# A change to a kernel

A Trainium2 kernel in raw Bass. Each change is traced through the code before it is run; then its result is given, and at the end why.

## The inputs

The reference program's inputs, by name, type and shape:

~~~text
x: float32 [4, 128, 512]
ctx_768: float32 [4, 2048, 384]
mask_BxS_bf1: bool [4, 128]
mask_BxS2_bf1: bool [4, 2048]
L0_xattn_Wq: float32 [512, 128]
L0_xattn_Wk: float32 [384, 128]
L0_xattn_Wv: float32 [384, 512]
L0_xattn_W_film_in: float32 [512, 1024]
L0_xattn_b_film_in: float32 [1024]
L0_xattn_W_film_out: float32 [512, 1024]
L0_xattn_b_film_out: float32 [1024]
L0_xattn_g_norm_in: float32 [512]
L0_xattn_b_norm_in: float32 [512]
L0_xattn_g_norm_out: float32 [512]
L0_xattn_b_norm_out: float32 [512]
L0_xattn_g_ffn: float32 [512]
L0_xattn_b_ffn: float32 [512]
L0_xattn_W1: float32 [512, 2048]
L0_xattn_b1: float32 [2048]
L0_xattn_W2: float32 [2048, 512]
L0_xattn_b2: float32 [512]
L0_xattn_log_dt: float32 [512]
L0_xattn_A_re: float32 [512, 64]
L0_xattn_A_im: float32 [512, 64]
L0_xattn_C_re: float32 [512, 64]
L0_xattn_C_im: float32 [512, 64]
L0_xattn_D_skip: float32 [512]
L0_xattn_mod_gate: float32 []
L0_attn_Wq: float32 [512, 512]
L0_attn_Wk: float32 [512, 512]
L0_attn_Wv: float32 [512, 512]
L0_attn_Wo: float32 [512, 512]
L0_ffn_gate_w: float32 [16, 512]
L0_ffn_w1: float32 [16, 512, 1024]
L0_ffn_w2: float32 [16, 1024, 512]
~~~

## The kernel

This version passes the check below. Parts that the changes do not touch are left out, as marked.

~~~python
import math
from contextlib import ExitStack
import numpy as np
import concourse.bass as bass
from concourse import mybir
P = 128
B, T, D = 4, 128, 512
G, DV = 2048, 384
XH, DH = 4, 32
TOPK = 32
NCH = 32
NST = 64
HID = 4 * D
NH = 16
E, F, CAP = 16, 1024, 80
KD = D // P
KV = DV // P
GC, GT = G // 512, G // P
NT = B * XH
LA, LB = 8, 16
SCALE = 1.0 / math.sqrt(DH)
EPS = 1e-5
MASKED = -1.0e30
TAKEN = -3.0e38
ROUND = float(1.5 * 2 ** 23)
TWO_PI = 6.283185
NSLOT = E * CAP
NROW = NSLOT + 2 * B * T
NXC = NSLOT // P
NPAIR, ROWS, TAIL = E // 2, 64, CAP - 64
FIRST = 2 * CAP + TAIL
XCH = [1] + [min((2 * CAP * (m + 1) + TAIL - 1) // P + 1, NXC) for m in range(1, NPAIR)] + [NXC]
GRP = [3 + 3 * m + XCH[m] - XCH[0] for m in range(NPAIR + 1)]
UP = [max(2 * m - 1, 0) for m in range(NPAIR)]
DOWN = [min(2 * m + 2, 2 * NPAIR - 1) for m in range(NPAIR)]
NPH, NSC = NT // 2, 5
VECS = ("b2", "g_out", "b_out")
PROJ = [("v", 0), ("v", 1), ("v", 2), ("q", 0), ("k", 0), ("v", 3)] + [(a, u) for u in range(1, 4) for a in "qk"]
PROJ_BANK = [6, 7, 6, 7, 6, 7, 6, 7, 6, 7, 6, 7]
CONST = {}
# ... lines 41 to 46 left out
NCONST = _at
NEAR = CONST["fxa"][0]
def shape_constants():
    c = np.zeros((P, NCONST), np.float32)
    def put(name, a):
        at, w = CONST[name]
        c[:, at:at + w] = a
# ... lines 54 to 85 left out
def sums_until(i):
    return 3 * (i // XH) + max(i % XH, 1)
def build(nc, I, out, xrows, yrows, kdram):
    fp32, bf16, u32, u8 = mybir.dt.float32, mybir.dt.bfloat16, mybir.dt.uint32, mybir.dt.uint8
    ALU, ACT, AX = mybir.AluOpType, mybir.ActivationFunctionType, mybir.AxisListType
    ctx = ExitStack()
    with ctx:
        def sb(name, shape, dt=fp32):
            return ctx.enter_context(nc.sbuf_tensor(name, shape, dt))
        class Sems(dict):
            def __missing__(self, name):
                self[name] = ctx.enter_context(nc.semaphore(name))
                return self[name]
        S_ = Sems()
        X = sb("X", [P, B, D])
        XT = sb("XT", [P, B, D])
        TT = sb("TT", [P, KD, D])
        QT = sb("QT", [P, B * T])
        CST = sb("CST", [P, NCONST])
        KA = sb("KA", [P, D])
        KP = sb("KP", [P, D])
        KB = sb("KB", [P, D])
        WQ = sb("WQ", [P, KD, P])
        WK = sb("WK", [P, KV, P])
        CCT = sb("CCT", [P, KV, B * T])
        CC = sb("CC", [P, DV])
        MU8 = sb("MU8", [P, G], u8)
        MROW = sb("MROW", [P, G], bf16)
        ONEB = sb("ONEB", [P, P], bf16)
        V32 = sb("V32", [P, 4, TOPK])
        FL = sb("FL", [P, 4])
        FQ = sb("FQ", [32, 4])
        SELB = sb("SELB", [P, B], bf16)
        FT = sb("FT", [32, 32])
        FTT = sb("FTT", [32, 32])
        FM = sb("FM", [1, 1], u32)
        EV = sb("EV", [P, TOPK])
        SM = sb("SM", [P, 4, 4])
        BN = sb("BN", [P, B, 6])
        MV = sb("MV", [P, B, 2])
        VE = sb("VE", [P, B])
        RS = sb("RS", [P, B])
        TM8 = sb("TM8", [P, B], u8)
        TM = sb("TM", [P, B])
        MG = sb("MG", [P, 1])
        DSK = sb("DSK", [P, KD])
        B1 = sb("B1", [P, HID // P])
        GFF = sb("GFF", [P, KD])
        BFF = sb("BFF", [P, KD])
# ... lines 135 to 138 left out
        PR = sb("PR", [P, B, E])
# ... lines 140 to 142 left out
        OH = sb("OH", [P, B, 2, E])
        PICK = sb("PICK", [P, B, E], bf16)
        TRIB = sb("TRIB", [P, P], bf16)
        RT = sb("RT", [P, B, E])
        RF = sb("RF", [P, B, E])
        R2 = sb("R2", [P, B, 2])
        SL = sb("SL", [P, B, 2])
        SLU = sb("SLU", [P, B, 2], u32)
        WT2 = sb("WT2", [P, B, 2])
        WS = sb("WS", [P, B, 4])
        EV3 = sb("EV3", [P, 1])
        GWT = sb("GWT", [P, KD, E])
        SCU = sb("SCU", [P, B, 2], u32)
        SC2 = sb("SC2", [P, B, 2])
        OKW = sb("OKW", [P, B, 2])
        LW = sb("LW", [P, B, 2])
        LS = sb("LS", [P, B, 2])
        IDB = sb("IDB", [P, P], bf16)
        CMB = sb("CMB", [P, P], bf16)
        WM = sb("WM", [P, 4, B])
        AR_W = 37888
        AR = sb("AR", [P, AR_W])
        def at(off, *shape):
            n = int(np.prod(shape))
            assert off + n <= AR_W
            v = AR[:, off:off + n]
            if len(shape) == 2:
                v = v.rearrange("p (a b) -> p a b", b=shape[1])
            elif len(shape) == 3:
                v = v.rearrange("p (a b c) -> p a b c", b=shape[1], c=shape[2])
            return v
        CTX = at(0, GT, DV)
        CXT = [at(6144, KV, 512), at(7680, KV, 512), at(0, KV, 512), at(1536, KV, 512)]
        KT = [at(9216, G), at(11264, G)]
        SC = [at(13312 + 2048 * n, G) for n in range(NSC)]
        W = [at(23552, G), X[:, :, :].rearrange("p b d -> p (b d)")]
        DS = TT[:, :, :].rearrange("p k d -> p (k d)")
        AT = at(25600, GT, P)
        XW = at(25600, G)
        ABC = at(25600, 4, D)
        SA = [at(31744 + 512 * n, D) for n in range(4)] + [CCT[:, n, :] for n in range(3)] \
            + [TT[:, n, :] for n in range(3)] + [at(31744 + 512 * n, D) for n in range(2)]
        ZT = at(27648, LB, P)
        MGN = at(29696, LB, P)
        PM = at(31744, P, LA)
        PW = at(32768, P, LA)
        AL, UT, A1, A2 = (at(33792 + 512 * n, D) for n in range(4))
        ZA = at(35840, P, LA)
        MA = at(36864, P, LA)
        KRAW = QT[:, :].rearrange("p (a b) -> p a b", b=P)
        KTD, DTE, RDEN = KA, KA, KP
        CAND = [KA[:, n * 256:(n + 1) * 256].rearrange("p (a b) -> p a b", b=8) for n in range(2)]
        RD = KP[:, :].rearrange("p (a b) -> p a b", b=LB)
        GRPS = P // 16
        GD = KB[:, :]
        WV = at(11264, KV, D)
        WFI = [at(6144 + 2 * D * k, 2 * D) for k in range(KD)]
        WFO = [at(o, 2 * D) for o in (19456, 20480, 13312, 14336)]
        G_IN, B_IN = at(10240, D), at(10752, D)
        BFI, BFO = at(29696, 2, D), at(30720, 2, D)
        CTT, XL = at(15360, KD, B * T), at(17408, B, D)
        U, US = [at(35840 + 512 * n, D) for n in range(4)], at(35328, D)
        GEL = at(0, HID // P, B * T)
        VEC = {n: at(11264 + 512 * k, D) for k, n in enumerate(VECS)}
        W1 = at(21504, KD, HID)
        W2 = at(29696, HID // P, D)
        WTR = at(21504, 4, KD, D)
        QA, KS, VA = at(29696, KD, B * T), at(31744, KD, B * T), at(33792, B, D)
        PB = at(35840, 4, B * T)
        PBT = at(13824, 4, B * T)
        ARC, AO = at(9728, B * T), at(19456, KD, B * T)
        ZRO = at(5632, D)
        XG = at(15872, NXC, D)
        XET = at(8192, KD, NSLOT + TAIL)
        EW = [at(0, 2, KD * F), at(29696, 2, KD * F), at(21504, 2, KD * F)]
        EW1 = [w.rearrange("p a (k n) -> p a k n", k=KD) for w in EW]
        EW2 = [w.rearrange("p a (k n) -> p a k n", k=F // P) for w in EW]
        GA = at(15872, B, 2, D)
        H, HTL = CCT[:, 0:2, :].rearrange("p a b -> p (a b)"), CCT[:, 2, :]
        HT = TT[:, 0:2, :].rearrange("p a (b c) -> p (a b) c", c=P)
        HTT = TT[:, 2, :].rearrange("p (a b) -> p a b", b=P)
        YT = [TT[:, 3, 0:256], TT[:, 3, 256:512]]
        Y = [XT[:, 0, :], XT[:, 1, :]]
        OWM, OWT = XT[:, 2, :], [XT[:, 3, :], KA[:, :]]
        OHF = at(13824, B, FIRST)
        OHM = KP[:, :].rearrange("p (a b) -> p a b", b=P)
        OHT = [v[:, :].rearrange("p (a b) -> p a b", b=P) for v in (KB, QT)]
        def c(name, rows=P):
            o, w = CONST[name]
            return CST[0:rows, o:o + w]
        ident = c("ident")
        PS = ctx.enter_context(nc.psum_tensor("PS", [P, 8, 512], fp32))
        block = ctx.enter_context(nc.Block())
        class Chain:
            def __init__(self, eng, name):
                self.eng, self.sem, self.n = eng, S_[name], 0
            def __call__(self, ins):
                self.n += 1
                ins.then_inc(self.sem, 1)
                self.eng.wait_ge(self.sem, self.n)
        @block.sync
        def _(eng):
            def load(dst, src, sem):
                eng.dma_start(dst, src).then_inc(S_[sem], 16)
            ctxv = I["ctx"].rearrange("b (j p) d -> b p j d", p=P)
            cxtv = I["ctxT"].rearrange("b (j p) g -> b p j g", p=P)
            def load_ctxT(n):
                b, k = divmod(n, GC)
                load(CXT[n if n < 4 else n % 2], cxtv[b, :, :, k * 512:k * 512 + 512],
                     f"ld_cxt{n if n < 4 else n % 2}")
            def load_ctx(b):
                for k in range(GC):
                    load(CTX[:, 4 * k:4 * k + 4, :], ctxv[b, :, 4 * k:4 * k + 4, :], f"ld_ctx{k}")
# ... lines 256 to 333 left out
            def load_half(s):
                for x in range(2):
                    if s in UP:
                        load(EW1[s % 3][:, x, :, :], w1v[2 * UP.index(s) + x], f"ld_e{s % 3}")
                    else:
                        load(EW2[s % 3][:, x, :, :], w2v[2 * DOWN.index(s) + x], f"ld_e{s % 3}")
# ... lines 340 to 351 left out
            for s in range(3, 2 * NPAIR):
                if s - 3 in UP:
                    eng.wait_ge(S_["m1_ps"], UP.index(s - 3) + 1)
                else:
                    eng.wait_ge(S_["m2_ps"], DOWN.index(s - 3) + 1)
                load_half(s)
            for b in range(B):
# ... lines 359 to 362 left out
        def _(eng):
            link = Chain(eng, "pool_chain")
            def rstd(n, lo=0, hi=B):
                eng.wait_ge(S_["var"], n)
                eng.tensor_tensor(RS[:, lo:hi], VE[:, lo:hi], c("mhalf")[:, lo:hi], ALU.pow).then_inc(S_["rstd"], 1)
# ... lines 368 to 385 left out
            def fractions(q):
                eng.wait_ge(S_["whole"], q + 1)
                eng.tensor_tensor(ZA, ZA, MA, ALU.subtract).then_inc(S_["frac"], 1)
                for half in (slice(0, LB // 2), slice(LB // 2, LB)):
                    last = eng.tensor_tensor(ZT[:, half, :], ZT[:, half, :], MGN[:, half, :], ALU.subtract)
                last.then_inc(S_["frac"], 1)
            def magnitudes(q):
                eng.wait_ge(S_["trig"], 2 * q + 1)
                eng.tensor_tensor(PM, ZA, MA, ALU.mult).then_inc(S_["pm"], 1)
                eng.wait_ge(S_["pm"], q + 1)
                for lo, hi in ((0, NST), (NST, 0)):
                    eng.dma_start(PW[hi:hi + NST], PM[lo:lo + NST]).then_inc(S_["swap"], 16)
                eng.wait_ge(S_["trig"], 2 * q + 2)
                eng.tensor_tensor(ZT[:, 0:LB // 2, :], ZT[:, 0:LB // 2, :], MGN[:, 0:LB // 2, :], ALU.mult)
                eng.tensor_tensor(ZT[:, LB // 2:LB, :], ZT[:, LB // 2:LB, :], MGN[:, LB // 2:LB, :], ALU.mult)\
                   .then_inc(S_["steps"], 1)
            def powers(q):
                eng.wait_ge(S_["swap"], 32 * (q + 1))
                a1, a2 = (v[:, q * P:(q + 1) * P].unsqueeze(2).broadcast_to([P, P, LA]) for v in (A1, A2))
                link(eng.tensor_tensor(PM, PM, a1, ALU.mult))
                link(eng.tensor_tensor(PW, PW, a2, ALU.mult))
                eng.tensor_tensor(PM, PM, PW, ALU.subtract).then_inc(S_["powers"], 1)
            def gains(b):
                eng.wait_ge(S_["xn"], b + 1)
                link(eng.tensor_tensor(XL[:, b, :], XL[:, b, :], G_IN, ALU.mult))
                eng.tensor_tensor(XL[:, b, :], XL[:, b, :], B_IN, ALU.add).then_inc(S_["xlg"], 1)
# ... lines 412 to 493 left out
            eng.wait_ge(S_["xg_ps"], NXC - 1)
            eng.wait_ge(S_["st_y0"], 16 * 6 * (NPAIR // 2))
            eng.wait_ge(S_["st_y1"], 16 * 6 * (NPAIR // 2 - 1))
            for b in range(B):
                for k in range(2):
                    eng.indirect_dma_start(GA[:, b, k, :], None, yrows, bass.IndirectOffsetOnAxis(
                        ap=SLU[:, b, k:k + 1], axis=0)).then_inc(S_[f"ld_g{b}"], 16)
        @block.scalar
        def _(eng):
            link = Chain(eng, "act_chain")
            def columns(b, bank, ps, done):
                eng.wait_ge(S_[ps], b + 1)
                eng.activation(TT[:, :, b * T:(b + 1) * T], PS[:, bank, :].rearrange("p (a b) -> p a b", b=T),
                               ACT.Copy).then_inc(S_[done], 1)
            def context_keys(b, chunks):
                for k in chunks:
                    n = GC * b + k
                    eng.wait_ge(S_["kt_ps"], n + 1)
                    if k == 0 and b >= 2:
                        eng.wait_ge(S_["s_ps"], 2 * GC * (b - 1))
                    eng.activation(KT[b % 2][:, k * 512:(k + 1) * 512], PS[:, 4 + n % 2, :], ACT.Copy)\
                       .then_inc(S_["kt_sb"], 1)
            def scores(m, chunks):
                for k in chunks:
                    n = GC * m + k
                    eng.wait_ge(S_["s_ps"], n + 1)
                    for j in range(2):
                        i = 2 * m + j
                        if k == 0 and i >= NSC:
                            eng.wait_ge(S_["masked"], i - NSC + 1)
                        eng.activation(SC[i % NSC][:, k * 512:(k + 1) * 512], PS[:, 2 * (k % 2) + j, :], ACT.Copy)\
                           .then_inc(S_["s_sb"], 1)
            def exponentials(m):
                eng.wait_ge(S_["topk"], m + 1)
                pair = [(i, V32[:, i % 4, :], SM[:, i % 4, :]) for i in (2 * m, 2 * m + 1)]
                for i, v, a in pair:
                    link(eng.activation(a[:, 0:1], v[:, 0:1], ACT.Copy, scale=-SCALE))
                for i, v, a in pair:
                    link(eng.activation(EV[:, :], v, ACT.Exp, bias=a[:, 0:1], scale=SCALE, accum_out=a[:, 1:2]))
# ... lines 533 to 541 left out
            def attended_rows(b, part):
                for k in part:
                    eng.wait_ge(S_["at_ps"], 4 * b + k + 1)
                    if b and k == 0:
                        eng.wait_ge(S_["cc_ps"], b)
                    eng.activation(AT[:, 4 * k:4 * k + 4, :], PS[:, 5 + k % 2, :]
                                   .rearrange("p (a b) -> p a b", b=P), ACT.Copy).then_inc(S_["at_sb"], 1)
            def attended(b):
                eng.wait_ge(S_["cc_ps"], b + 1)
                eng.activation(CC[:, :], PS[:, 6, 0:DV], ACT.Copy, scale=TM[:, b:b + 1]).then_inc(S_["cc_sb"], 1)
                eng.wait_ge(S_["cct_ps"], b + 1)
                eng.activation(CCT[:, :, b * T:(b + 1) * T], PS[:, 6, 0:DV].rearrange("p (a b) -> p a b", b=P),
                               ACT.Copy).then_inc(S_["cct_sb"], 1)
            def lag_turns(q):
                ut = UT[:, q * P:(q + 1) * P]
                if q:
                    eng.wait_ge(S_["g_ps"], q)
                for k in range(LA):
                    eng.activation(ZA[:, :, k], ut, ACT.Identity, bias=c("off1"), scale=float(LB * k))
            def step_turns(q):
                ut = UT[:, q * P:(q + 1) * P]
                for k in range(LB):
                    last = eng.activation(ZT[:, k, :], ut, ACT.Identity, bias=c("off1"), scale=float(k))
                last.then_inc(S_["turn"], 1)
            def powers(q):
                al = AL[:, q * P:(q + 1) * P]
                eng.wait_ge(S_["frac"], 2 * q + 2)
                link(eng.activation(ZA, ZA, ACT.Sin, scale=TWO_PI))
                link(eng.activation(ZT, ZT, ACT.Sin, scale=TWO_PI))
                eng.preload_act_table_set("natural_log_exp_and_others")
                for k in range(LA):
                    last = eng.activation(MA[:, :, k], al, ACT.Exp, scale=float(LB * k))
                last.then_inc(S_["trig"], 1)
                for k in range(LB):
                    last = eng.activation(MGN[:, k, :], al, ACT.Exp, scale=float(k))
                last.then_inc(S_["trig"], 1)
            def text_columns(b, bank):
                eng.wait_ge(S_["tr_ps"], b + 1)
                eng.activation(TT[:, :, b * T:(b + 1) * T], PS[:, bank, :].rearrange("p (a b) -> p a b", b=T),
                               ACT.Copy).then_inc(S_["tr_sb"], 1)
            eng.wait_ge(S_["ld_x"], 16)
            eng.dma_start(DTE[:, :], I["log_dt"].partition_broadcast(P)).then_inc(S_["ld_dt"], 16)
# ... lines 584 to 591 left out
            eng.wait_ge(S_["q_ps"], 1)
            eng.activation(QT[:, 0:T], PS[:, 6, 0:T], ACT.Copy).then_inc(S_["q_sb"], 1)
            eng.wait_ge(S_["ut"], 1)
            lag_turns(0)
# ... lines 596 to 606 left out
            for m in range(NPH + 1):
# ... lines 608 to 628 left out
                else:
# ... lines 630 to 636 left out
                    if m == 0:
                        for b in range(1, B):
                            text_columns(b, (5, 7)[b % 2])
                        eng.wait_ge(S_["q_ps"], 2)
                        eng.activation(QT[:, T:B * T], PS[:, 6, T:B * T], ACT.Copy).then_inc(S_["q_sb"], 1)
                    if m == 2:
                        eng.wait_ge(S_["ld_small"], 16 * 7)
                        link(eng.activation(TM[:, :], TM8[:, :], ACT.Copy))
                    if 2 <= q < 4:
                        attended(q - 2)
# ... lines 647 to 650 left out
            for k in range(KD):
                eng.wait_ge(S_["ct_ps"], k + 1)
                eng.activation(CTT[:, k, 0:3 * T], PS[:, k, 0:3 * T], ACT.Copy, scale=MG[:, 0:1])\
                   .then_inc(S_["ct_sb"], 1)
            eng.wait_ge(S_["ld_bf"], 32)
            for v in (BFI, BFO):
                eng.activation(v[:, 0, :], v[:, 0, :], ACT.Identity, bias=c("one"), scale=MG[:, 0:1])\
                   .then_inc(S_["gate"], 1)
                eng.activation(v[:, 1, :], v[:, 1, :], ACT.Copy, scale=MG[:, 0:1]).then_inc(S_["gate"], 1)
            attended_rows(3, range(4))
            attended(3)
            eng.wait_ge(S_["kt2_ps"], 1)
            eng.activation(KTD[:, :], PS[:, 5, :], ACT.Copy).then_inc(S_["ktd"], 1)
            eng.wait_ge(S_["ct_ps"], KD + 1)
            eng.activation(CTT[:, :, 3 * T:B * T], PS[:, 0, :].rearrange("p (a b) -> p a b", b=T),
                           ACT.Copy, scale=MG[:, 0:1]).then_inc(S_["ct_sb"], 1)
            eng.wait_ge(S_["spec_ps"], 1)
            for dst, bank in ((KA, 4), (KP, 5), (KB, 7)):
                eng.activation(dst[:, :], PS[:, bank, :], ACT.Copy).then_inc(S_["spec"], 1)
            def ffn_columns(b):
                eng.wait_ge(S_["th_ps"], b + 1)
                for k in range(KD):
                    last = eng.activation(TT[:, k, b * T:(b + 1) * T], PS[:, 5, k * P:(k + 1) * P], ACT.Identity,
                                          bias=BFF[:, k:k + 1], scale=GFF[:, k:k + 1])
                last.then_inc(S_["th_sb"], 1)
# ... lines 676 to 684 left out
            def projected(n):
                a, u = PROJ[n]
                dst = {"q": QA, "k": KS, "v": VA}[a]
                eng.wait_ge(S_["qkv_ps"], n + 1)
                eng.activation(dst[:, u, :], PS[:, PROJ_BANK[n], :], ACT.Copy).then_inc(S_["qkv_sb"], 1)
            def exponents(u):
                for j in range(4):
                    eng.wait_ge(S_["a_shift"], 4 * u + j + 1)
                    eng.activation(PB[:, j, :], PB[:, j, :], ACT.Exp, scale=SCALE).then_inc(S_["a_exp"], 1)
            def row_reciprocals(u):
                eng.wait_ge(S_["av_ps"], u + 1)
                if u:
                    eng.wait_ge(S_["ao_sb"], u)
                link(eng.activation(ARC, PS[:, 7, :], ACT.Ln))
                eng.activation(ARC, ARC, ACT.Exp, scale=-1.0).then_inc(S_["a_rec"], 1)
            def weights(u, part):
                for j in part:
                    eng.wait_ge(S_["pt_ps"], 4 * u + j + 1)
                    if u and j == 0:
                        eng.wait_ge(S_["av_ps"], u)
                    eng.activation(PBT[:, j, :], PS[:, 4 + j % 2, :], ACT.Copy).then_inc(S_["pt_sb"], 1)
            for n in range(3):
                projected(n)
# ... lines 708 to 728 left out
            eng.wait_ge(S_["lg_ps"], 1)
            eng.activation(PR[:, 0:3, :], PS[:, 6, 0:3 * E].rearrange("p (a b) -> p a b", b=E), ACT.Sigmoid)\
               .then_inc(S_["probs"], 1)
            eng.wait_ge(S_["lg_ps"], 2)
            eng.activation(PR[:, 3, :], PS[:, 7, 0:E], ACT.Sigmoid).then_inc(S_["probs"], 1)
            for j in range(2):
                eng.wait_ge(S_["first_ps"], j + 1)
                eng.activation(XET[:, 2 * j:2 * j + 2, 0:FIRST], PS[:, j, 0:2 * FIRST]
                               .rearrange("p (a b) -> p a b", b=FIRST), ACT.Copy).then_inc(S_["first_sb"], 1)
            def pair_gelu(m):
                eng.wait_ge(S_["m1_ps"], m + 1)
                if m:
                    eng.wait_ge(S_["ht_ps"], 3 * m)
                eng.activation(H[:, 0:512], PS[:, 4, :], ACT.Gelu).then_inc(S_["h_sb"], 1)
                eng.activation(H[:, 512:1024], PS[:, 5, :], ACT.Gelu).then_inc(S_["h_sb"], 1)
                eng.activation(HTL, PS[:, 6, :], ACT.Gelu).then_inc(S_["h_sb"], 1)
            pair_gelu(0)
            for m in range(NPAIR):
                if m + 1 < NPAIR:
                    pair_gelu(m + 1)
                y, yt, st = Y[m % 2], YT[m % 2], f"st_y{m % 2}"
                eng.wait_ge(S_["m2_ps"], m + 1)
                if m >= 2:
                    eng.wait_ge(S_[st], 16 * 6 * (m // 2))
                eng.activation(y, PS[:, m % 2, :], ACT.Copy).then_inc(S_["y_sb"], 1)
                eng.activation(yt, PS[:, 2, 0:256], ACT.Copy).then_inc(S_["y_sb"], 1)
                if m + 1 < NPAIR:
                    eng.wait_ge(S_["y_sb"], 2 * (m + 1))
                    for x in range(2):
                        r = (2 * m + x) * CAP
                        eng.dma_start(yrows[r:r + ROWS, :], y[ROWS * x:ROWS * x + ROWS, :]).then_inc(S_[st], 16)
                        for n in range(2):
                            q = ROWS * x + 32 * n
                            eng.dma_start(yrows[r + ROWS:r + CAP, 256 * n:256 * n + 256], yt[q:q + TAIL, :])\
                               .then_inc(S_[st], 16)
        @block.vector
        def _(eng):
            link = Chain(eng, "dve_chain")
            exact_link = Chain(eng, "exact_chain")
            count = [0]
            def stats(src, b):
                count[0] += 1
                link(eng.bn_stats(out=BN[:, b, :], in_=src[:, b, :]))
                link(eng.bn_aggr(out=MV[:, b, :], in_=BN[:, b, :]))
                eng.tensor_scalar(VE[:, b:b + 1], MV[:, b, 1:2], EPS, None, ALU.add).then_inc(S_["var"], 1)
                return count[0]
            def normal(src, b, n, gain=None, bias=None, done=None):
                eng.wait_ge(S_["rstd"], n)
                last = eng.tensor_scalar(XL[:, b, :], src[:, b, :], MV[:, b, 0:1], RS[:, b:b + 1],
                                         ALU.subtract, ALU.mult)
                if gain is not None:
                    link(last)
                    link(eng.tensor_tensor(XL[:, b, :], XL[:, b, :], gain, ALU.mult))
                    last = eng.tensor_tensor(XL[:, b, :], XL[:, b, :], bias, ALU.add)
                if done:
                    last.then_inc(S_[done], 1)
                else:
                    link(last)
            def exact(i):
                s, v = SC[i % NSC], V32[:, i % 4, :]
                n0 = exact_link.n
                for r in range(TOPK // 8):
                    src = s if r == 0 else XW
                    exact_link(eng.max(v[:, 8 * r:8 * r + 8], src))
                    exact_link(eng.match_replace(out=XW, in_to_replace=v[:, 8 * r:8 * r + 8], in_values=src,
                                                 imm_value=TAKEN))
                exact_link(eng.tensor_scalar(XW, XW, TAKEN, None, ALU.is_equal))
                exact_link(eng.tensor_scalar(XW, XW, -TAKEN, TAKEN, ALU.mult, ALU.add))
                exact_link(eng.tensor_tensor(s, s, XW, ALU.add))
                return exact_link.n - n0
            def chunk_maxima(i):
                s, per = SC[i % NSC], 512 * NCH // G
                for k in range(GC):
                    eng.wait_ge(S_["s_sb"], 2 * (GC * (i // 2) + k) + i % 2 + 1)
                    for n in range(per * k, per * (k + 1)):
                        last = eng.max(CAND[0][:, n, :], s[:, n * G // NCH:(n + 1) * G // NCH])
                link(last)
# ... lines 806 to 836 left out
            def masked(i):
                eng.wait_ge(S_["e_done"], i + 1)
                eng.scalar_tensor_tensor(out=W[i % 2], in0=SC[i % NSC], in1=W[i % 2],
                                         scalar=V32[:, i % 4, TOPK - 1:TOPK],
                                         op0=ALU.is_ge, op1=ALU.mult).then_inc(S_["masked"], 1)
            def whole(q):
                eng.wait_ge(S_["turn"], q + 1)
                link(eng.tensor_scalar(MA, ZA, ROUND, -ROUND, ALU.add, ALU.add))
                eng.tensor_scalar(MGN, ZT, ROUND, -ROUND, ALU.add, ALU.add).then_inc(S_["whole"], 1)
            def diagonal(q):
                eng.wait_ge(S_["g_ps"], q + 1)
                m = c("diag").unsqueeze(1).broadcast_to([P, P, 4])
                link(eng.tensor_tensor(GD.rearrange("p (a b) -> p a b", b=4),
                                       PS[:, 7, :].rearrange("p (a b) -> p a b", b=4), m, ALU.mult))
                eng.reduce_sum(RD[:, GRPS * q:GRPS * (q + 1), :],
                               GD.rearrange("p (a b c) -> p a b c", b=LB, c=4), AX.X).then_inc(S_["diag"], 1)
# ... lines 853 to 910 left out
            def modulate(b):
                xl = XL[:, b, :]
                eng.wait_ge(S_["xlg"], b + 1)
                eng.wait_ge(S_["fi_ps"], b + 1)
                link(tt(US, PS[:, 0, :], BFI[:, 0, :], add))
                link(tt(xl, xl, US, mul))
                link(tt(xl, PS[:, 1, :], xl, add))
                tt(xl, xl, BFI[:, 1, :], add).then_inc(S_["x2"], 1)
            def last_powers():
                eng.wait_ge(S_["swap"], 32 * 4)
                a1, a2 = (v[:, 3 * P:4 * P].unsqueeze(2).broadcast_to([P, P, LA]) for v in (A1, A2))
                link(tt(PM, PM, a1, mul))
                link(tt(PW, PW, a2, mul))
                tt(PM, PM, PW, sub).then_inc(S_["powers"], 1)
# ... lines 925 to 964 left out
            def shift(u):
                for j in range(4):
                    n = 4 * u + j
                    s = PS[:, j, :].rearrange("p (a b) -> p a b", b=T)
                    eng.wait_ge(S_["as_ps"], n + 1)
                    link(eng.reduce_max(WM[:, j, :], s, AX.X))
                    if u:
                        eng.wait_ge(S_["pt_ps"], n - 3)
                    tt(PB[:, j, :].rearrange("p (a b) -> p a b", b=T), s,
                       WM[:, j, :].unsqueeze(2).broadcast_to([P, B, T]), sub).then_inc(S_["a_shift"], 1)
# ... lines 975 to 988 left out
            for b in range(B):
# ... lines 990 to 992 left out
                if b >= 2:
                    r = slice(0, 3) if b == 2 else slice(3, B)
                    n = r.stop - r.start
                    link(eng.tensor_copy(I8F[:, r, :], I8[:, r, 0:2]))
# ... lines 997 to 1002 left out
            link(eng.scalar_tensor_tensor(out=RT[:, :, :], in0=PS[:, 6, 0:B * E].rearrange("p (a b) -> p a b", b=E),
                                          scalar=1.0, in1=PICK[:, :, :], op0=add, op1=mul))
            for x, lo, w in ((0, 0, CAP), (1, CAP, CAP), (2, 2 * CAP, TAIL)):
                tt(OHF[:, :, lo:lo + w], c("slot")[:, 1:w + 1].unsqueeze(1).broadcast_to([P, B, w]),
                   RT[:, :, x:x + 1].broadcast_to([P, B, w]), ALU.is_equal).then_inc(S_["ohf"], 1)
            for k in range(2):
                link(tt(RF[:, :, :], RT[:, :, :], OH[:, :, k, :], mul))
                link(eng.reduce_sum(R2[:, :, k], RF[:, :, :], AX.X))
            link(ts(OKW[:, :, :], R2[:, :, :], float(CAP + 1), None, ALU.is_lt))
            spare = c("spare").rearrange("p (a b) -> p a b", b=2)
            link(eng.scalar_tensor_tensor(out=SL[:, :, :], in0=I8F[:, :, :], scalar=float(CAP), in1=R2[:, :, :],
                                          op0=mul, op1=add))
            link(eng.scalar_tensor_tensor(out=SC2[:, :, :], in0=SL[:, :, :], scalar=-1.0, in1=spare, op0=add, op1=sub))
            link(tt(SC2[:, :, :], SC2[:, :, :], OKW[:, :, :], mul))
            link(tt(SC2[:, :, :], SC2[:, :, :], spare, add))
            eng.tensor_copy(SCU[:, :, :], SC2[:, :, :]).then_inc(S_["slots"], 1)
            link(ts(SL[:, :, :], SL[:, :, :], -1.0, float(NSLOT - 2 * CAP - 1), add, ALU.min))
            eng.tensor_copy(SLU[:, :, :], SL[:, :, :]).then_inc(S_["gslots"], 1)
            link(tt(WS[:, :, 0], V8[:, :, 0], V8[:, :, 1], add))
# ... lines 1022 to 1032 left out
            for b in range(B):
                for x in range(2):
                    rank, w = RT[:, b, E - 2 + x:E - 1 + x], LS[:, b, x:x + 1]
                    link(ts(OHM[:, b, ROWS * x:ROWS * x + ROWS], c("slot")[:, 1:ROWS + 1], rank, w, ALU.is_equal, mul))
                    for n in range(2):
                        q = ROWS * x + 32 * n
                        link(ts(OHT[n][:, b, q:q + TAIL], c("slot")[:, ROWS + 1:CAP + 1], rank, w, ALU.is_equal, mul))
            link(eng.memset(XET[:, :, NSLOT:NSLOT + TAIL], 0.0))
            eng.memset(EV3[:, :], 0.0).then_inc(S_["ohl"], 1)
            def row_columns(n, g):
                lo = max(n * P, FIRST)
                eng.wait_ge(S_["xg_ps"], n)
                eng.tensor_copy(XET[:, :, lo:(n + 1) * P], PS[:, (3, 7)[g % 2], :]
                                .rearrange("p (a b) -> p a b", b=P)[:, :, lo - n * P:P]).then_inc(S_["tg_sb"], 1)
# ... lines 1047 to 1066 left out
        def _(eng):
            mm = eng.matmul
            def tr(dst, src, rows=P, **kw):
                return eng.transpose(dst, src, c("ident", rows)[:, 0:rows])
            def text_columns(b, bank):
                eng.wait_ge(S_["xt"], b + 1)
                for k in range(KD):
                    last = tr(PS[:, bank, k * P:(k + 1) * P], XT[:, b, k * P:(k + 1) * P])
                last.then_inc(S_["tr_ps"], 1)
            def queries(lo, hi):
                eng.wait_ge(S_["tr_sb"], hi)
                for k in range(KD):
                    last = mm(PS[:, 6, lo * T:hi * T], WQ[:, k, :], TT[:, k, lo * T:hi * T],
                              start=k == 0, stop=k == KD - 1)
                last.then_inc(S_["q_ps"], 1)
            def columns(b, bank, xl, done):
                eng.wait_ge(S_["xl"], xl + b + 1)
                for k in range(KD):
                    last = tr(PS[:, bank, k * P:(k + 1) * P], XL[:, b, k * P:(k + 1) * P])
                last.then_inc(S_[done], 1)
            def context_keys(b, chunks):
                for k in chunks:
                    n = GC * b + k
                    slot = n if n < 4 else n % 2
                    eng.wait_ge(S_[f"ld_cxt{slot}"], 16 * (n // 2 if n >= 4 else 1) if slot < 2 else 16)
                    if n >= 2:
                        eng.wait_ge(S_["kt_sb"], n - 1)
                    for j in range(KV):
                        last = mm(PS[:, 4 + n % 2, :], WK[:, j, :], CXT[slot][:, j, :],
                                  start=j == 0, stop=j == KV - 1)
                    last.then_inc(S_["kt_ps"], 1)
# ... lines 1098 to 1115 left out
            def attended_rows(b, part):
                eng.wait_ge(S_["added"], 3 * (b + 1))
                eng.wait_ge(S_["kt_sb"], GC * min(b + 3, B))
                eng.wait_ge(S_["cct_sb"], b)
                for k in part:
                    if k >= 2:
                        eng.wait_ge(S_["at_sb"], 4 * b + k - 1)
                    for g in range(4):
                        n = 4 * k + g
                        last = tr(PS[:, 5 + k % 2, g * P:(g + 1) * P], DS[:, n * P:(n + 1) * P])
                    last.then_inc(S_["at_ps"], 1)
            def context_rows(b):
                eng.wait_ge(S_["at_sb"], 4 * (b + 1))
                for g in range(GT):
                    if g % 4 == 0:
                        eng.wait_ge(S_[f"ld_ctx{g // 4}"], 16 * (b + 1))
                    last = mm(PS[:, 6, 0:DV], AT[:, g, :], CTX[:, g, :], start=g == 0, stop=g == GT - 1)
                last.then_inc(S_["cc_ps"], 1)
            def attended(b):
                eng.wait_ge(S_["cc_sb"], b + 1)
                for k in range(KV):
                    last = tr(PS[:, 6, k * P:(k + 1) * P], CC[:, k * P:(k + 1) * P])
                last.then_inc(S_["cct_ps"], 1)
            def lags(q):
                eng.wait_ge(S_["powers"], q + 1)
                eng.wait_ge(S_["steps"], q + 1)
                if q:
                    eng.wait_ge(S_["diag"], q)
                for g in range(GRPS):
                    for j in range(4):
                        d = slice(16 * g + 4 * j, 16 * g + 4 * j + 4)
                        last = mm(PS[32 * j:32 * j + 32, 7, 64 * g:64 * g + 64],
                                  PM[:, d, :].rearrange("p m a -> p (m a)"), ZT[:, :, d], start=True, stop=True)
                last.then_inc(S_["g_ps"], 1)
# ... lines 1150 to 1162 left out
            for m in range(NPH + 1):
# ... lines 1164 to 1174 left out
                else:
# ... lines 1176 to 1189 left out
                    if 1 <= q < 4:
                        lags(q - 1)
            def film(b, w, bank, sem):
                for j in range(2):
                    for k in range(KD):
                        last = mm(PS[:, bank + j, :], CTT[:, k, b * T:(b + 1) * T], w[k][:, j * D:(j + 1) * D],
                                  start=k == 0, stop=k == KD - 1)
                last.then_inc(S_[sem], 1)
            def film_in(b):
                if b:
                    eng.wait_ge(S_["x2"], b)
                eng.wait_ge(S_["ct_sb"], KD if b < 1 else KD + 1)
                film(b, WFI, 0, "fi_ps")
            def film_out(b):
                eng.wait_ge(S_["x3"], b)
                film(b, WFO, 6, "fo_ps")
            def transform(b):
                eng.wait_ge(S_["x2"], b + 1)
                eng.wait_ge(S_["yf"], b)
                for n, m in enumerate(("fxa", "fxb")):
                    last = mm(PS[:, 2 + n, :], c(m), XL[:, b, :], start=True, stop=True)
                last.then_inc(S_["xf_ps"], 1)
            def inverse(b):
                eng.wait_ge(S_["yf"], b + 1)
                eng.wait_ge(S_["x3"], b)
                mm(PS[:, 4, :], c("ga"), U[0], start=True, stop=False)
                mm(PS[:, 4, :], c("gb"), U[2], start=False, stop=True).then_inc(S_["y_ps"], 1)
            eng.wait_ge(S_["ld_wv"], 16)
            eng.wait_ge(S_["cct_sb"], 3)
# ... lines 1219 to 1242 left out
            eng.wait_ge(S_["ktd"], 1)
            for m, bank in (("fxa", 4), ("fkp", 5), ("fkb", 7)):
                last = mm(PS[:, bank, :], c(m), KTD[:, :], start=True, stop=True)
            last.then_inc(S_["spec_ps"], 1)
            film_in(1)
# ... lines 1248 to 1260 left out
            def up(f, lo, hi):
                for k in range(KD):
                    last = mm(PS[:, f % 8, lo * T:hi * T], W1[:, k, f * P:(f + 1) * P], TT[:, k, lo * T:hi * T],
                              start=k == 0, stop=k == KD - 1)
                return last
# ... lines 1266 to 1287 left out
            def project(n):
                a, u = PROJ[n]
                if n >= 2:
                    eng.wait_ge(S_["qkv_sb"], n - 1)
                for k in range(KD):
                    if a == "v":
                        last = mm(PS[:, PROJ_BANK[n], :], TT[:, k, u * P:(u + 1) * P], WTR[:, 2, k, :],
                                  start=k == 0, stop=k == KD - 1)
                    else:
                        last = mm(PS[:, PROJ_BANK[n], :], WTR[:, "qk".index(a), k, u * P:(u + 1) * P], TT[:, k, :],
                                  start=k == 0, stop=k == KD - 1)
                last.then_inc(S_["qkv_ps"], 1)
# ... lines 1300 to 1309 left out
            def block_scores(u):
                eng.wait_ge(S_["qkv_sb"], 5 if u == 0 else 6 + 2 * u)
                for j in range(4):
                    if u:
                        eng.wait_ge(S_["a_shift"], 4 * u - 3 + j)
                    mm(PS[:, j, :].rearrange("p (a b) -> p a b", b=T), IDB[:, :],
                       CMB[:, :].unsqueeze(1).broadcast_to([P, B, T]), start=True, stop=False)
                for b in range(B):
                    t = slice(b * T, (b + 1) * T)
                    for j in range(4):
                        r = slice(DH * j, DH * j + DH)
                        last = mm(PS[:, j, t], QA[r, u, t], KS[r, u, t], start=False, stop=b == B - 1)
                        if b == B - 1:
                            last.then_inc(S_["as_ps"], 1)
            def block_transposes(u, part):
                for j in part:
                    n = 4 * u + j
                    eng.wait_ge(S_["a_exp"], n + 1)
                    if n >= 2:
                        eng.wait_ge(S_["pt_sb"], n - 1)
                    for b in range(B):
                        last = tr(PS[:, 4 + j % 2, b * P:(b + 1) * P], PB[:, j, b * T:(b + 1) * T])
                    last.then_inc(S_["pt_ps"], 1)
            def output(b, ks):
                t = slice(b * T, (b + 1) * T)
                if ks[0] == 0:
                    eng.wait_ge(S_["a_shift"], 13 + b)
                for k in ks:
                    last = mm(PS[:, b, :], AO[:, k, t], WTR[:, 3, k, :], start=k == 0, stop=k == KD - 1)
                if ks[-1] == KD - 1:
                    last.then_inc(S_["o_ps"], 1)
            def block_values(u):
# ... lines 1342 to 1345 left out
                for b in range(B):
                    t = slice(b * T, (b + 1) * T)
                    for j in range(4):
                        r, h = slice(DH * j, DH * j + DH), 4 * u + j
                        mm(PS[r, 6, t], VA[:, b, DH * h:DH * h + DH], PBT[:, j, t], start=True, stop=True)
                for j in range(4):
                    r = slice(DH * j, DH * j + DH)
                    last = mm(PS[r, 7, :], c("ones")[:, 0:DH], PBT[:, j, :], start=True, stop=True)
                last.then_inc(S_["av_ps"], 1)
            eng.wait_ge(S_["maskb"], 3)
# ... lines 1356 to 1383 left out
            def gate(b):
                eng.wait_ge(S_["tm_sb"], b + 1)
                for k in range(KD):
                    last = mm(PS[:, 6 + b // 3, b % 3 * E:(b % 3 + 1) * E], TT[:, k, b * T:(b + 1) * T], GWT[:, k, :],
                              start=k == 0, stop=k == KD - 1)
                return last
# ... lines 1390 to 1402 left out
            def row_columns(n, g):
                eng.wait_ge(S_[f"ld_xg{n // 2}"], 16)
                if g >= 2:
                    eng.wait_ge(S_["tg_sb"], g - 1)
                for k in range(KD):
                    last = tr(PS[:, (3, 7)[g % 2], k * P:(k + 1) * P], XG[:, n, k * P:(k + 1) * P])
                last.then_inc(S_["xg_ps"], 1)
            def pair_up(m):
                w, a, s = EW1[UP[m] % 3], 2 * m * CAP, UP[m]
                eng.wait_ge(S_[f"ld_e{s % 3}"], 32 * (s // 3 + 1))
                if m:
                    eng.wait_ge(S_["tg_sb"], GRP[m] - 3)
                    eng.wait_ge(S_["h_sb"], 3 * m)
                else:
                    eng.wait_ge(S_["first_sb"], 2)
                for j in range(2):
                    for k in range(KD):
                        for q in range(4):
                            x, at_ = q // 2, a + CAP * (q // 2) + 32 * (q % 2)
                            mm(PS[32 * q:32 * q + 32, 4 + j, :], XET[:, k, at_:at_ + 32],
                               w[:, x, k, 512 * j:512 * j + 512], start=k == 0, stop=k == KD - 1)
                for k in range(KD):
                    for q in range(4):
                        x, j, at_ = q // 2, q % 2, a + CAP * (q // 2) + ROWS
                        last = mm(PS[32 * q:32 * q + 32, 6, :], XET[:, k, at_:at_ + 32],
                                  w[:, x, k, 512 * j:512 * j + 512], start=k == 0, stop=k == KD - 1)
                last.then_inc(S_["m1_ps"], 1)
            def pair_down(m):
                w, s = EW2[DOWN[m] % 3], DOWN[m]
                eng.wait_ge(S_[f"ld_e{s % 3}"], 32 * (s // 3 + 1))
                eng.wait_ge(S_["tg_sb"], GRP[m + 1])
                if m:
                    eng.wait_ge(S_["y_sb"], 2 * m)
                for f in range(F // P):
                    for q in range(4):
                        mm(PS[32 * q:32 * q + 32, m % 2, :], HT[:, f, 32 * q:32 * q + 32], w[:, q // 2, f, :],
                           start=f == 0, stop=f == F // P - 1)
                for f in range(F // P):
                    for q in range(4):
                        x, n = q // 2, q % 2
                        at_ = ROWS * x + 32 * (f // 4)
                        last = mm(PS[32 * q:32 * q + 32, 2, 0:256], HTT[:, f % 4, at_:at_ + 32],
                                  w[:, x, f, 256 * n:256 * n + 256], start=f == 0, stop=f == F // P - 1)
                last.then_inc(S_["m2_ps"], 1)
            eng.wait_ge(S_["ohf"], 3)
            for j in range(2):
                for x in range(2):
                    k = 2 * j + x
                    for b in range(B):
                        last = mm(PS[:, j, x * FIRST:(x + 1) * FIRST], XL[:, b, k * P:(k + 1) * P], OHF[:, b, :],
                                  start=b == 0, stop=b == B - 1)
                last.then_inc(S_["first_ps"], 1)
            pair_up(0)
            eng.wait_ge(S_["ohl"], 1)
            for n, src in enumerate((OHM, OHT[0], OHT[1])):
                if n == 2:
                    eng.wait_ge(S_["tg_sb"], 1)
                for b in range(B):
                    last = tr(PS[:, (3, 7)[n % 2], b * P:(b + 1) * P], src[:, b, :])
                last.then_inc(S_["ow_ps"], 1)
            for m in range(NPAIR):
                for n in range(XCH[m], XCH[m + 1]):
                    row_columns(n, GRP[m] + n - XCH[m])
                eng.wait_ge(S_["h_sb"], 3 * (m + 1))
                for j in range(3):
                    g = GRP[m + 1] - 3 + j
                    eng.wait_ge(S_["tg_sb"], g - 1)
                    for f in range(4):
                        src = H[:, (4 * j + f) * P:(4 * j + f + 1) * P] if j < 2 else HTL[:, f * P:(f + 1) * P]
                        last = tr(PS[:, (3, 7)[g % 2], f * P:(f + 1) * P], src)
                    last.then_inc(S_["ht_ps"], 1)
                if m + 1 < NPAIR:
                    pair_up(m + 1)
                pair_down(m)
            eng.wait_ge(S_["y_sb"], 2 * NPAIR)
            for b in range(B):
                t, bank = slice(b * T, (b + 1) * T), (4, 5, 3, 7)[b]
                mm(PS[:, bank, :], OWM[:, t], Y[(NPAIR - 1) % 2], start=True, stop=False)
                mm(PS[:, bank, 0:256], OWT[0][:, t], YT[(NPAIR - 1) % 2], start=False, stop=False)
                mm(PS[:, bank, 256:512], OWT[1][:, t], YT[(NPAIR - 1) % 2], start=False, stop=True)\
                    .then_inc(S_["last_ps"], 1)
_ARGS = {"x": "x", "ctx": "ctx_768", "ctxT": "ctx_768", "mask_x": "mask_BxS_bf1", "mask_ctx": "mask_BxS2_bf1",
         "Wq": "L0_xattn_Wq", "Wk": "L0_xattn_Wk", "Wv": "L0_xattn_Wv", "W_film_in": "L0_xattn_W_film_in",
         "b_film_in": "L0_xattn_b_film_in", "W_film_out": "L0_xattn_W_film_out",
         "b_film_out": "L0_xattn_b_film_out", "g_in": "L0_xattn_g_norm_in", "b_in": "L0_xattn_b_norm_in",
         "g_out": "L0_xattn_g_norm_out", "b_out": "L0_xattn_b_norm_out", "g_ffn": "L0_xattn_g_ffn",
         "b_ffn": "L0_xattn_b_ffn", "W1": "L0_xattn_W1", "b1": "L0_xattn_b1", "W2": "L0_xattn_W2",
         "b2": "L0_xattn_b2", "log_dt": "L0_xattn_log_dt", "A_re": "L0_xattn_A_re", "A_im": "L0_xattn_A_im",
         "C_re": "L0_xattn_C_re", "C_im": "L0_xattn_C_im", "D_skip": "L0_xattn_D_skip",
         "mod_gate": "L0_xattn_mod_gate", "Aq": "L0_attn_Wq", "Ak": "L0_attn_Wk", "Av": "L0_attn_Wv",
         "Ao": "L0_attn_Wo", "gate_w": "L0_ffn_gate_w", "w1": "L0_ffn_w1", "w2": "L0_ffn_w2"}
def kernel(**inputs):
    import numpy as _np
    import concourse.bacc as _bacc
    from concourse import mybir as _mybir
    from concourse.bass_utils import run_bass_kernel_spmd as _run
    nc = _bacc.Bacc("TRN2", target_bir_lowering=False, num_devices=1)
    arrays, aps = {}, {}
    for name, arg in _ARGS.items():
        a = _np.asarray(inputs[arg])
        if name in ("A_re", "A_im", "C_re", "C_im", "Aq", "Ak", "Av", "Ao", "gate_w", "mask_x"):
# ... lines 1504 to 1514 left out
        aps[name] = nc.dram_tensor(f"in_{name}", a.shape, _mybir.dt.from_np(a.dtype), kind="ExternalInput").ap()
    arrays["in_consts"] = shape_constants()
    aps["consts"] = nc.dram_tensor("in_consts", (P, NCONST), _mybir.dt.float32, kind="ExternalInput").ap()
    out = nc.dram_tensor("out", (B, T, D), _mybir.dt.float32, kind="ExternalOutput").ap()
    xrows = nc.dram_tensor("token_rows", (NROW, D), _mybir.dt.float32, kind="Internal").ap()
    yrows = nc.dram_tensor("expert_rows", (NSLOT - 2 * CAP, D), _mybir.dt.float32, kind="Internal").ap()
    kdram = nc.dram_tensor("s4d_kernel", (D, LA * LB), _mybir.dt.float32, kind="Internal").ap()
    build(nc, aps, out, xrows, yrows, kdram)
    r = _run(nc, [arrays], core_ids=[0])
    return r.results[0]["out"]
~~~

## The check

Each version is built for the chip and then run in the instruction-level simulator with its race detector on. The run must end, and the outputs must be finite and agree with the reference within bounds. A version can fail by a data race, a semaphore race, a deadlock, NaN or inf, wrong values, a read of memory that it has not written, or a refusal by the build. The simulator fills memory that was never written with NaN and refuses most reads of bytes that still belong to an earlier tile.

## Change 1, to the kernel above

~~~diff
--- before.py
+++ after.py
@@ -747,20 +747,25 @@
                 if m + 1 < NPAIR:
                     pair_gelu(m + 1)
                 y, yt, st = Y[m % 2], YT[m % 2], f"st_y{m % 2}"
-                eng.wait_ge(S_["m2_ps"], m + 1)
+                eng.wait_ge(S_["mt_ps"], m + 1)
                 if m >= 2:
                     eng.wait_ge(S_[st], 16 * 6 * (m // 2))
-                eng.activation(y, PS[:, m % 2, :], ACT.Copy).then_inc(S_["y_sb"], 1)
                 eng.activation(yt, PS[:, 2, 0:256], ACT.Copy).then_inc(S_["y_sb"], 1)
                 if m + 1 < NPAIR:
-                    eng.wait_ge(S_["y_sb"], 2 * (m + 1))
+                    eng.wait_ge(S_["y_sb"], 2 * m + 1)
+                    for x in range(2):
+                        r = (2 * m + x) * CAP + ROWS
+                        for n in range(2):
+                            q = ROWS * x + 32 * n
+                            eng.dma_start(yrows[r:r + TAIL, 256 * n:256 * n + 256], yt[q:q + TAIL, :])\
+                               .then_inc(S_[st], 16)
+                eng.wait_ge(S_["m2_ps"], m + 1)
+                eng.activation(y, PS[:, m % 2, :], ACT.Copy).then_inc(S_["y_sb"], 1)
+                if m + 1 < NPAIR:
+                    eng.wait_ge(S_["y_sb"], 2 * m + 2)
                     for x in range(2):
                         r = (2 * m + x) * CAP
                         eng.dma_start(yrows[r:r + ROWS, :], y[ROWS * x:ROWS * x + ROWS, :]).then_inc(S_[st], 16)
-                        for n in range(2):
-                            q = ROWS * x + 32 * n
-                            eng.dma_start(yrows[r + ROWS:r + CAP, 256 * n:256 * n + 256], yt[q:q + TAIL, :])\
-                               .then_inc(S_[st], 16)
         @block.vector
         def _(eng):
             link = Chain(eng, "dve_chain")
@@ -1435,14 +1440,15 @@
                     eng.wait_ge(S_["y_sb"], 2 * m)
                 for f in range(F // P):
                     for q in range(4):
-                        mm(PS[32 * q:32 * q + 32, m % 2, :], HT[:, f, 32 * q:32 * q + 32], w[:, q // 2, f, :],
-                           start=f == 0, stop=f == F // P - 1)
-                for f in range(F // P):
-                    for q in range(4):
                         x, n = q // 2, q % 2
                         at_ = ROWS * x + 32 * (f // 4)
                         last = mm(PS[32 * q:32 * q + 32, 2, 0:256], HTT[:, f % 4, at_:at_ + 32],
                                   w[:, x, f, 256 * n:256 * n + 256], start=f == 0, stop=f == F // P - 1)
+                last.then_inc(S_["mt_ps"], 1)
+                for f in range(F // P):
+                    for q in range(4):
+                        last = mm(PS[32 * q:32 * q + 32, m % 2, :], HT[:, f, 32 * q:32 * q + 32], w[:, q // 2, f, :],
+                                  start=f == 0, stop=f == F // P - 1)
                 last.then_inc(S_["m2_ps"], 1)
             eng.wait_ge(S_["ohf"], 3)
             for j in range(2):
@@ -1474,12 +1480,16 @@
                 if m + 1 < NPAIR:
                     pair_up(m + 1)
                 pair_down(m)
+            bank = (4, 5, 3, 7)
+            eng.wait_ge(S_["y_sb"], 2 * NPAIR - 1)
+            for s in range(B):
+                for q in range(4):
+                    b, n, r = (q + s) % B, q % 2, slice(32 * q, 32 * q + 32)
+                    mm(PS[:, bank[b], 256 * n:256 * n + 256], OWT[n][r, b * T:(b + 1) * T],
+                       YT[(NPAIR - 1) % 2][r, :], start=s == 0, stop=False)
             eng.wait_ge(S_["y_sb"], 2 * NPAIR)
             for b in range(B):
-                t, bank = slice(b * T, (b + 1) * T), (4, 5, 3, 7)[b]
-                mm(PS[:, bank, :], OWM[:, t], Y[(NPAIR - 1) % 2], start=True, stop=False)
-                mm(PS[:, bank, 0:256], OWT[0][:, t], YT[(NPAIR - 1) % 2], start=False, stop=False)
-                mm(PS[:, bank, 256:512], OWT[1][:, t], YT[(NPAIR - 1) % 2], start=False, stop=True)\
+                mm(PS[:, bank[b], :], OWM[:, b * T:(b + 1) * T], Y[(NPAIR - 1) % 2], start=False, stop=True)\
                     .then_inc(S_["last_ps"], 1)
 _ARGS = {"x": "x", "ctx": "ctx_768", "ctxT": "ctx_768", "mask_x": "mask_BxS_bf1", "mask_ctx": "mask_BxS2_bf1",
          "Wq": "L0_xattn_Wq", "Wk": "L0_xattn_Wk", "Wv": "L0_xattn_Wv", "W_film_in": "L0_xattn_W_film_in",
~~~

### Trace

1. The diff, hunk by hunk.
- ACT loop: the wait before `yt` becomes `mt_ps >= m+1`. `yt` (from bank 2) is copied first and its four tail DMAs follow. Then come `m2_ps`, the copy of `y` (bank `m % 2`) and two row DMAs. Touches `y_sb`, `st_y0/1`, `yrows`.
- `pair_down`: the tail matmuls (bank 2, `HTT`) move ahead of the main ones (bank `m % 2`, `HT`). New semaphore `mt_ps`; `m2_ps` now sits on the last main matmul.
- End of PE: 16 matmuls of K=32 from `OWT[n][r]` and `YT[1][r]` into banks 4, 5, 3, 7 after `y_sb >= 15`. Then four K=128 `OWM` matmuls after `y_sb >= 16`, which carry `last_ps`.

2. `mt_ps` counts. PE increments it once per m, eight times. ACT waits for 1..8. The `Sems` dictionary creates it on first use, under one name on both engines. The total number of semaphores cannot be formed from the printed lines; the growth is one.

3. `y_sb` counts. Trip 0: `yt` gives 1, the wait is `2 * m + 1` = 1; `y` gives 2, the wait is 2. Trip 3: 7, then 8. Trip 7: 15, then 16, with no DMA. All increments come from ACT, whose queue is strict FIFO by the Trainium skill's PSUM page, so 15 means the last `yt`. PE's `eng.wait_ge(S_["y_sb"], 2 * m)` in `pair_down(m)` still means both copies of m-1. Each DMA source is waited for before its DMA is issued.

4. Can the store counts drift? Trip m still issues 4 + 2 = 6 DMAs on `st_y{m % 2}`. Trips 0, 2, 4, 6 give 384 and trips 1, 3, 5 give 288, which equals the pool's waits of 16·6·4 and 16·6·3. Before writing `yt` at m=2, ACT waits for `st_y0 >= 96`, the full count of trip 0, and no trip-2 DMA has been issued yet. That wait covers both `yt` and the later `y`. m=7 waits for 288, all of trips 1, 3 and 5.
Tail rows run from `(2m+x)*80+64` for 16 rows, as before. The highest end is 14·80 = 1120, the size of `yrows`.

5. Is bank 2 or bank `m % 2` exposed? After `mt_ps`, ACT reads bank 2 while PE writes bank 0 or 1: different banks. `pair_down(m+1)` writes bank 2 only after `y_sb >= 2(m+1)`. Bank `m % 2` is read after `m2_ps`, on the final matmul. DVE copies use banks 3 and 7, and `pair_up` uses 4, 5, 6. No pair of engines meets in a bank.

6. Inputs of the moved tail matmuls. `eng.wait_ge(S_["tg_sb"], GRP[m + 1])` precedes both loops, and GRP counts all three hidden groups, so `HTT` is ready. Readers that wait on `m2_ps` (the weight loader, and whatever waits in the left-out DVE lines) still get "both loops done": the TensorE page states that matmuls complete in program order.

7. Could the earlier `mt_ps` wait let `yt` overwrite something live? `YT` lies in `TT[:, 3, :]`. The text columns were read by `gate` matmuls, earlier in PE order than any `mt_ps`. At m=2 and after, step 4 covers the store.

8. Deadlock. ACT in trip m does `pair_gelu(m+1)` first, needing `m1_ps >= m+2`; PE issues `pair_up(m+1)` before `pair_down(m)` and needs from ACT only `h_sb >= 3(m+1)` there, given by `pair_gelu(m)`. PE then needs `y_sb >= 2m`, from trip m-1. In the end section, `y_sb >= 15` needs `mt_ps >= 8` and 16 needs `m2_ps >= 8`, both increments issued earlier by PE. No cycle.

9. Values of the split combination. Block q of `YT` holds expert x = q//2, column half n = q%2, as `pair_down` writes it. DVE writes `OHT[n][:, b, q:q+TAIL]` for q = 64x + 32n, so `OHT[0]` has weights in row blocks 0 and 2, and `OHT[1]` in 1 and 3. The old K=128 product multiplied the remaining blocks too. Are those zero? The clearing of `OHT` is not printed, but the old product was right only if they added nothing. The new code takes `OWT[0]` for q 0, 2 into columns 0:256 and `OWT[1]` for q 1, 3 into 256:512. Per bank b, s = 0..3 visits q = (b-s) mod 4, so all four blocks appear once.

10. Written bits. s=0: (q0, bank 4, cols 0:256), (q1, bank 5, cols 256:512), (q2, bank 3, cols 0:256), (q3, bank 7, cols 256:512), all `start=True`. s=1: (q0, bank 5, cols 0:256) with `start=False`, on columns never started. Does stale gelu input get added? The PSUM page gives the zero region as the whole 2 KiB bank over the written quadrants; M=128 writes all four. The bits of cols 0:256 are clear, so this overwrites. s=2: (q0, bank 3, cols 0:256) adds to q2's. Last, `OWM` over 512 columns adds everywhere, since both halves are set. Each bank gets exactly one start, its first.

11. Operand legality. K=32 at partitions 0, 32, 64, 96 for both operands, M=128, N=256. `block_scores` prints the same form, `QA[r, u, t]` with r at 32j. Both operands are fp32 in SBUF, and the output starts at partition 0.

12. Banks at the start of the 16 matmuls. Banks 4 and 5: `h_sb >= 24` was waited for before the last hidden transposes. Banks 3 and 7: `tg_sb >= GRP[8]` in `pair_down(7)`. `OWM` and both `OWT` copies precede those in the tg count, as far as the groups numbered from 0 show. None relied on `y_sb` = 16. `YT[1]` is ready at 15.

13. Row tiles in one bank. The PSUM page warns that two TensorE writes from different row tiles into one bank × quadrant collide when simultaneous, and that software must prevent it. Within one s the banks are 4, 5, 3, 7 in rotation, all distinct. Across s: (s=0, q1) writes bank 5, and three instructions later (s=1, q0) writes bank 5 with no wait between. Row group 0 comes free when (s=0, q0) ends, slightly before q1 ends (starts about 4 ns apart), so a short overlap on silicon is conceivable. `block_scores` ties each bank to one row tile; here that discipline is loosened. Completion order is program order, so sums and bits land in sequence. The remaining question is whether the check treats same-queue matmuls three apart as conflicting; the Trainium skill does not say. The bank rotation removes the adjacent case. This one stays open.

14. The `OWM` matmuls use all row groups, so they follow every row tile. `last_ps` sits on the final matmul of each bank, and its reader touches only that completed bank.

15. Weighing. Counts, stores, bits, values and progress close. The riskiest access is the reuse of a bank by a different row tile, closed in values by in-order completion and eased by `b = (q + s) % B`, but not closed by any semaphore. The forecast is that the version passes, with a PSUM bank conflict as the main alternative.

Verdict before the run: it passes the check (chance of passing: 73 in 100).

### Result

The version failed with a data race.

~~~text
PsumBankConflict: PSUM bank conflict (core 0): PE WRITE(PS) and the earlier PE WRITE(PS) both use PSUM bank 5, partitions 0-31, and nothing orders them: the earlier instruction is PE instruction #2135 and engine PE is only synchronized with PE instructions through #2101. PSUM collision: two Tensor Engine matmuls from different row tiles (stationary operands at SBUF partitions 32 and 0, tiling mode 32x128) write the same PSUM bank quadrant (partitions 0-127 and 0-127) without ordering. The PE array runs different row tiles of one tiling mode concurrently; on trn2 this is NRT error 1004 (PSUM_COLLISION) at 4 or more fp32 columns per matmul and silently wrong sums at 1-2 columns.
Prior Instruction I-6288 :  PE Matmult out=[dt.float32@PS_set+2816:[[4096, 128], [1, 256]]] in=[dt.float32@TT_set+67328:[[2048, 32], [1, 256]], dt.float32@KA_set+16512:[[512, 32], [1, 128]]] start_tensor_calc=True stop_tensor_calc=False tile_size=(32, 128) tile_position=(32, 0) 
Current Instruction I-6291 :  PE Matmult out=[dt.float32@PS_set+2560:[[4096, 128], [1, 256]]] in=[dt.float32@TT_set+1792:[[2048, 32], [1, 256]], dt.float32@XT_set+1664:[[2048, 32], [1, 128]]] start_tensor_calc=False stop_tensor_calc=False tile_size=(32, 128) tile_position=(0, 0) 
~~~

## Trying a fix

Step 13 already found it: the message's instruction #2135 (I-6288), row tile (32, 0), is s=0, q=1; I-6291, row tile (0, 0), is s=1, q=0. Both write bank 5 unordered. K=128 tail products remove the row tiles and keep the early start.

~~~diff
--- before.py
+++ after.py
@@ -1483,9 +1483,8 @@
             bank = (4, 5, 3, 7)
             eng.wait_ge(S_["y_sb"], 2 * NPAIR - 1)
-            for s in range(B):
-                for q in range(4):
-                    b, n, r = (q + s) % B, q % 2, slice(32 * q, 32 * q + 32)
-                    mm(PS[:, bank[b], 256 * n:256 * n + 256], OWT[n][r, b * T:(b + 1) * T],
-                       YT[(NPAIR - 1) % 2][r, :], start=s == 0, stop=False)
+            for b in range(B):
+                for n in range(2):
+                    mm(PS[:, bank[b], 256 * n:256 * n + 256], OWT[n][:, b * T:(b + 1) * T],
+                       YT[(NPAIR - 1) % 2], start=n == 0, stop=False)
             eng.wait_ge(S_["y_sb"], 2 * NPAIR)
             for b in range(B):
~~~

Every matmul into banks 4, 5, 3 and 7 now uses all row groups, so queue order suffices. The products are those of the passing version; each bank has one start, and its second half overwrites on cleared bits before `OWM` adds. Counts stay unchanged. The remaining risks are the simulator's handling of the unstarted half and the early `y_sb` count of 15 while 16 follows from the same engine. Passing is likely. Chance of passing: 90 in 100.

The patched version passed the check.

The pass confirms the cure: each bank's tail products keep queue order at K=128. It gives up the concurrency of the K=32 row tiles; the early tail copies and stores stay. The patched version was not run on a chip. "Every matmul into banks 4, 5, 3 and 7 now uses all row groups" holds only for the end section: `block_scores` writes bank 3 with K=32 slices, all of one row tile, so needs no mending.

## Why change 1 failed

The deciding rule is stated by the message and by the Trainium skill's PSUM page: different row tiles may not write one bank and quadrant at the same time, and software must order them; disjoint columns do not help. Before the change every combining matmul had K=128, one tile over all rows. A chip would be exposed too: 256 columns is above the 4 at which error 1004 was measured.

The trace in hindsight. Step 13 found the exact pair, then wrote "Completion order is program order, so sums and bits land in sequence". In-order completion does not keep two tiles from writing at once; the PSUM page reports error 1004 or wrong sums for such pairs. The TensorE page gives starts about 4 ns apart across row tiles, so row group 0 can come free and take the later matmul while the earlier one still writes; a gap of three instructions does not order them. Step 13 was also wrong to leave the distance as an open question for the check: the PSUM page's rule, which that step itself cites, exempts no distance in the queue. Step 15 then called the access "closed in values by in-order completion", which is false. Rotation only avoids reuse within one s; each bank still gets all four row tiles, twelve cross-tile reuses in all. `block_scores` keeps each bank's K=32 matmuls on one row tile, as step 13 noted, and that difference should have decided the forecast. The counts in steps 2, 3 and 4 and the bit order in step 10 hold.

To carry over. When matmuls use fewer than all the row groups, list for each PSUM bank which row tiles write it; writes from two different row tiles of one tiling mode to one bank and quadrant must be kept from running at once, for example by a wait on the earlier one's completion, or be put on one row tile or at full height, and neither disjoint columns, rotation of banks nor in-order completion replaces it.
